# A change to a kernel

A Trainium2 kernel in Tile for eight cores. Each change is traced through the code before it is run; then its result is given, and at the end why.

## The inputs

From the reference program:

~~~python
kernel_name = 'mk_macaron_d1_jaxref_r8_d07b52'
~~~

The reference program's inputs, by name, type and shape, before any split over the cores:

~~~text
L0_attn_x: bfloat16 [4, 1024, 128]
L0_attn_w_qkv: bfloat16 [128, 384]
L0_attn_w_proj: bfloat16 [128, 128]
L0_ffn_router_w: bfloat16 [128, 14]
L0_ffn_rms_w: bfloat16 [14, 128]
L0_ffn_w1: bfloat16 [14, 128, 256]
L0_ffn_w2: bfloat16 [14, 256, 128]
L0_ffn_rms_w_s: bfloat16 [2, 128]
L0_ffn_w1_s: bfloat16 [2, 128, 256]
L0_ffn_w2_s: bfloat16 [2, 256, 128]
~~~

## The kernel

This version passes the check below. Lines that stand in the diff are not repeated here, as marked.

~~~python
import math
import ml_dtypes
import numpy as np
import concourse.bass as bass
from concourse import mybir
from concourse.libnrt import PhysicalAddress, get_dma_mask_from_physical, logical_to_physical_core_id
F32 = mybir.dt.float32
BF16 = mybir.dt.bfloat16
U32 = mybir.dt.uint32
ACT = mybir.ActivationFunctionType
ALU = mybir.AluOpType
AX = mybir.AxisListType
EPS = 1e-5
RMS_EPS = 1.1920929e-07
GATE_EPS = 1e-9
NODE = 128
CHIP = 8
H, DH = 16, 8
SCALE = DH ** -0.5
def input_shard_spec():
    return {"L0_attn_x": (("core_a", "core_b"), None, None)}
def _bf(a):
    return np.asarray(a, np.float32).astype(ml_dtypes.bfloat16)
def _split3(v):
    v = np.asarray(v, np.float64)
    hi = _bf(v).astype(np.float64)
    mid = _bf(v - hi).astype(np.float64)
    lo = _bf(v - hi - mid).astype(np.float64)
    return hi, mid, lo
def _tables():
    slopes = np.array([2.0 ** (-0.5 * (i + 1)) for i in range(H)]) / SCALE
    hi, mid, lo = _split3(slopes)
    kc = np.zeros((2, 128, 8, 2, 64), np.float32)
    qc = np.zeros((2, 128, 512), np.float32)
    mk = np.zeros((2, 128, 64), np.float32)
    sc = np.zeros((128, 8), np.float32)
    u = np.arange(512)
    for par in range(2):
        tok_own = 2 * u + par
        tok_peer = 2 * u + 1 - par
        for r in range(4):
            for s, tok in enumerate((tok_own, tok_peer)):
                t2 = tok.reshape(8, 64)
                for j in range(3):
                    kc[par, 32 * r + 8 + j, :, s, :] = 8 * (t2 // 8)
                    kc[par, 32 * r + 11 + j, :, s, :] = t2 % 8
            for j in range(2):
                qc[par, 32 * r + 14 + j] = 128 * (u // 64) + 64
        w = np.arange(64)
        ktok = np.concatenate([2 * w + par, 2 * w + 1 - par])
        qtok = 2 * w + par
        mk[par] = (ktok[:, None] <= qtok[None, :])
    for g in range(4):
        for r in range(4):
            h = 4 * g + r
            for j in range(2):
                sc[32 * r + 8 + 3 * j, g] = hi[h]
                sc[32 * r + 9 + 3 * j, g] = mid[h]
                sc[32 * r + 10 + 3 * j, g] = lo[h]
                sc[32 * r + 14 + j, 4 + g] = -(hi, mid)[j][h]
    return kc.reshape(2, 128, 1024), qc, mk, sc
def kernel(tc, ins, outs):
    nc = tc.nc
    x_in = ins["L0_attn_x"]
    out = outs[0]
    kc_np, qc_np, mk_np, sc_np = _tables()
    kc_d = nc.inline_tensor(_bf(kc_np), name="kc_tab")
    qc_d = nc.inline_tensor(_bf(qc_np), name="qc_tab")
    mk_d = nc.inline_tensor(_bf(mk_np), name="mk_tab")
    sc_d = nc.inline_tensor(sc_np, name="sc_tab")
    idf_d = nc.inline_tensor(np.eye(128, dtype=np.float32), name="idf_tab")
    idb_d = nc.inline_tensor(_bf(np.eye(128)), name="idb_tab")
    misc_np = np.zeros((128, 24), np.float32)
# ... lines 74 to 80 stand in the diff
        tc.sbuf_pool(name="big", bufs=1) as bp,
        tc.sbuf_pool(name="work", bufs=2) as wp,
# ... lines 83 to 91 stand in the diff
        nc.sync.dma_start(xt[:], xv[bass.ds(par, 1)].squeeze(0))
        rms_b = cp.tile([16, 128], BF16, name="rms_b")
        nc.scalar.dma_start(rms_b[0:2, :], ins["L0_ffn_rms_w_s"][:])
        nc.scalar.dma_start(rms_b[2:16, :], ins["L0_ffn_rms_w"][:])
        idb = cp.tile([128, 128], BF16, name="idb")
        nc.scalar.dma_start(idb[:], idb_d[:])
        w1 = bp.tile([128, 16, 256], BF16, name="w1")
        w2 = bp.tile([128, 16, 2, 128], BF16, name="w2")
        nc.scalar.dma_start(w1[:, 0:2], ins["L0_ffn_w1_s"][:].rearrange("e d f -> d e f"))
        misc = cp.tile([128, 24], F32, name="misc")
        nc.scalar.dma_start(misc[:], misc_d[:])
        idf = cp.tile([128, 128], F32, name="idf")
        nc.scalar.dma_start(idf[:], idf_d[:])
        nc.sync.dma_start(w1[:, 2:6], ins["L0_ffn_w1"][0:4].rearrange("e d f -> d e f"))
        rw_b = cp.tile([128, 14], BF16, name="rw_b")
        nc.scalar.dma_start(rw_b[:], ins["L0_ffn_router_w"][:])
        nc.scalar.dma_start(w2[:, 0:2], ins["L0_ffn_w2_s"][:].rearrange("e (p c) d -> p e c d", c=2))
        for a, b in ((4, 10), (10, 14)):
            nc.sync.dma_start(w1[:, 2 + a:2 + b], ins["L0_ffn_w1"][a:b].rearrange("e d f -> d e f"))
        for a, b in ((0, 4), (4, 10), (10, 14)):
            nc.sync.dma_start(w2[:, 2 + a:2 + b], ins["L0_ffn_w2"][a:b].rearrange("e (p c) d -> p e c d", c=2))
        wqkv = bp.tile([128, 3, 4, 4, 8], BF16, name="wqkv")
        nc.sync.dma_start(wqkv[:], ins["L0_attn_w_qkv"][:].rearrange("d (t g r k) -> d t g r k", t=3, g=4, r=4))
        wpj = bp.tile([128, 128], BF16, name="wpj")
        nc.sync.dma_start(wpj[:], ins["L0_attn_w_proj"][:])
        kc = bp.tile([128, 2, 512], BF16, name="kc")
        nc.sync.dma_start(kc[:], kc_d[:].rearrange("two p (s n) -> two p s n", s=2)[bass.ds(par, 1)].squeeze(0))
        qc = bp.tile([128, 512], BF16, name="qc")
        nc.sync.dma_start(qc[:], qc_d[:][bass.ds(par, 1)].squeeze(0))
        mk = cp.tile([128, 64], BF16, name="mk")
        nc.sync.dma_start(mk[:], mk_d[:][bass.ds(par, 1)].squeeze(0))
        sc = cp.tile([128, 8], F32, name="sc")
        nc.sync.dma_start(sc[:], sc_d[:])
        warm = cp.tile([128, 512], BF16, name="warm")
        nc.vector.memset(warm[:], 0.0)
# ... lines 127 to 135 stand in the diff
        wqa = bp.tile([128, 2, 4, 4, 32], BF16, name="wqa")
        vaug = bp.tile([128, 8, 16, 32], BF16, name="vaug")
        hown = bp.tile([128, 2, 256], BF16, name="hown")
        hpeer = bp.tile([128, 2, 256], BF16, name="hpeer")
        kaug = [bp.tile([128, 2, 512], BF16, name="kaug%d" % g) for g in range(4)]
        qaug = [bp.tile([128, 512], BF16, name="qaug%d" % g) for g in range(4)]
# ... lines 142 to 256 stand in the diff
                for e in range(2):
# ... lines 258 to 287 stand in the diff
            for t in range(2):
                nc.vector.tensor_scalar(hn[:, t], x1[:, 2 * s + t], mv[:, t, 0:1], rs[:, t:t + 1], ALU.subtract, ALU.mult)
                nc.tensor.transpose(tp[:, 128 * t:128 * t + 128], hn[:, t], idb[:])
            yield
            nc.vector.tensor_copy(hown[:, s], tp[:])
        def phys(logical):
            return logical_to_physical_core_id(logical, 0, trn_type="TRN2")
        def engines(src, dst, n, skip=0):
            free = get_dma_mask_from_physical(src, dst)
            got = [e for e in range(16) if free >> e & 1][skip:skip + n]
            assert len(got) == n, (src, dst, free)
            return sum(1 << e for e in got)
        def send_peer(cc, s):
            for arm in tc.SwitchCoreId([mybir.EngineType.Pool], n=NODE):
                me = arm.pa.phys
                base = arm.logical - arm.logical % CHIP
                peer = phys(base + ((arm.logical % CHIP) ^ 1))
                pa = PhysicalAddress.from_phys(peer)
                cc.remote_dma(
                    hpeer[:, s], hown[:, s], remote_sem=cc.sems[s], pid=pa.pnc, routing_id=pa.rid,
                    dma_engine_mask=engines(me, peer, 8),
                )
            cc.wait_inc(cc.sems[s], 8, acquire=[hpeer[:, s]])
        def send_root(cc, s, fin):
            for arm in tc.SwitchCoreId([mybir.EngineType.Pool], n=NODE):
                me = arm.pa.phys
                rank = arm.logical % CHIP
                root = phys(arm.logical - rank)
                pa = PhysicalAddress.from_phys(root)
                for t in range(2):
                    cc.remote_dma(
                        obuf[:, 2 * s + t, rank // 2, rank % 2], fin[:, t], remote_sem=cc.sems[2 + s], pid=pa.pnc, routing_id=pa.rid,
                        dma_engine_mask=engines(me, root, 4, 4 * t),
                    )
                if rank == 0:
                    cc.wait_inc(cc.sems[2 + s], 64, acquire=[obuf[:, 2 * s:2 * s + 2]])
        def ho(s):
            return hown[:, s].rearrange("p (a n) -> p a n", a=4)
        def hp(s):
            return hpeer[:, s].rearrange("p (a n) -> p a n", a=4)
        def do_q(s, g):
            qp = pm.tile([128, 256], F32, name="qp", tag="m")
            nc.tensor.matmul(qp[:], wqa[:, 0, g].rearrange("d r k -> d (r k)"), hown[:, s], start=True, stop=True)
            nc.vector.scalar_tensor_tensor(qaug[g][:, 256 * s:256 * s + 256], qp[:], sc[:, g:g + 1], qc[:, 256 * s:256 * s + 256], ALU.add, ALU.add)
        def do_k(s, g):
            kp = pm.tile([128, 4, 2, 64], F32, name="kp", tag="m")
            wk = wqa[:, 1, g].rearrange("d r k -> d (r k)")
            nc.tensor.matmul(kp[:, :, 0], wk, ho(s), start=True, stop=True)
            nc.tensor.matmul(kp[:, :, 1], wk, hp(s), start=True, stop=True)
            nc.vector.scalar_tensor_tensor(kaug[g][:, s], kp[:].rearrange("p a b n -> p (a b n)"), sc[:, 4 + g:5 + g], kc[:, s], ALU.add, ALU.add)
        def do_v(s):
            wv = wqkv[:, 2].rearrange("d g r k -> d (g r k)")
            vp = pm.tile([128, 4, 16, 8], F32, name="vp", tag="m")
            for i, hx in enumerate((ho(s), hp(s))):
                for b in range(4):
                    nc.tensor.matmul(vp[64 * i:64 * i + 64, b].rearrange("p h k -> p (h k)"), hx[:, b], wv, start=True, stop=True, tile_position=(0, 64 * i))
            nc.vector.tensor_copy(vaug[:, 4 * s:4 * s + 4, :, 0:8].rearrange("p b h k -> p (b h) k"), vp[:].rearrange("p b h k -> p (b h) k"))
        def g_qk(s, gs, first_v=False):
            for n, g in enumerate(gs):
                if not (s and g < 0):
                    do_k(s, g)
                yield
                if first_v and n == 0:
                    do_v(s)
                    yield
        def g_q(s, gs):
            for g in gs:
                do_q(s, g)
                yield
        def s_units(s, gs):
            b = 4 * s
            units = []
            for g in gs:
                for rp in range(2):
                    if s:
                        units.append((rp, 512, [(g, 0, 0, 256, 0), (g, 1, 0, 256, 256)], False))
                        units.append((rp, 512, [(g, 2, 0, 256, 0), (g, 3, 0, 256, 256)], False))
                    units.append((rp, 512, [
                        (g, b, 0, 256, 192), (g, b + 3, 192, 64, 0), (g, b + 2, 128, 64, 64), (g, b + 1, 64, 64, 128),
                        (g, b + 2, 192, 64, 448)], True))
            for rp in range(2):
                units.append((rp, 256, [(gs[0], b + 1, 128, 128, 0), (gs[1], b + 1, 128, 128, 128)], False))
            return units
        def attention(hooks):
            units = []
            for s in range(2):
                for gs in ((0, 1), (2, 3)):
                    us = s_units(s, gs)
                    for n, u in enumerate(us):
                        units.append((s, gs, n, len(us), u))
            accs = {}
            done = {}
            seen = set()
# ... lines 381 to 389 stand in the diff
                        nc.tensor.matmul(
                            accs[(s, g)][32 * r:32 * r + 32, q0:q0 + w], vaug[:, kb, 4 * g + r], P[:, i, o:o + w],
                            start=(s, g, r) not in seen, stop=(n >= tot - 2),
                            tile_position=(0, 32 * r), skip_group_check=True,
                        )
                        seen.add((s, g, r))
# ... lines 396 to 405 stand in the diff
                    for j in range(2):
                        r = 2 * rp + j
                        ks = kaug[g][32 * r:32 * r + 16, kb // 4, 128 * (kb % 4):128 * (kb % 4) + 128]
                        nc.tensor.matmul(
                            S[:, j, o:o + w], ks, qaug[g][32 * r:32 * r + 16, 256 * s + q0:256 * s + q0 + w],
                            start=True, stop=True, tile_position=(32 * r, 0),
                        )
                P = pp_.tile([128, 2, 512], BF16, name="P")
                nc.scalar.activation(P[:, :, 0:wid], S[:, :, 0:wid], ACT.Exp, scale=SCALE)
                if masked:
# ... lines 416 to 444 stand in the diff
            pp = pm.tile([128, 2, 128], F32, name="pp", tag="m")
            for t in range(2):
                nc.tensor.matmul(pp[:, t], oT[:, t], wpj[:], start=True, stop=True)
            nc.vector.tensor_tensor(x2[:, 2 * s:2 * s + 2], pp[:], x1[:, 2 * s:2 * s + 2], ALU.add)
            yield
        def chain(*gens):
            for g in gens:
                yield from g
        nc.gpsimd.memset(obuf[:], 0.0)
        ov = out[:].rearrange("b (t p q) d -> p t b (q d)", t=4, q=2)
        ENG = {mybir.EngineType.Activation, mybir.EngineType.PE, mybir.EngineType.DVE}
# ... lines 456 to 586 stand in the diff
                    else:
                        lag = min(n - 6, 5)
                    while len(held) > lag:
                        flush(held.pop(0))
                    if n < 8:
                        next(f, None)
                while held:
                    flush(held.pop(0))
            for s in range(2):
                send_root(cc, s, fin[s])
                for t in range(2 * s, 2 * s + 2):
                    nc.sync.dma_start(ov[:, t], obuf[:, t].rearrange("p b q d -> p b (q d)"))
~~~

## The check

Each version is built for the chip and then run in the instruction-level simulator with its race detector on. The run must end, and the outputs must be finite and agree with the reference within bounds. A version can fail by a data race, a semaphore race, a deadlock, NaN or inf, wrong values, a read of memory that it has not written, or a refusal by the build. The simulator fills memory that was never written with NaN and refuses most reads of bytes that still belong to an earlier tile. Tile gives a tile its slot at its first write; tiles of one tag take their slots in the order in which the code first writes them, while other ready work may be reordered; a deadlock over slots is found when the kernel is built.

## Change 1, to the kernel above

~~~diff
--- before.py
+++ after.py
@@ -74,7 +74,7 @@
     misc_np[:, 0:14] = np.arange(14)[None, :]
     misc_np[:, 16:20] = -0.5
     misc_d = nc.inline_tensor(misc_np, name="misc_tab")
-    gd = [nc.dram_tensor("gates_dram%d" % s, [14, 256], BF16) for s in range(4)]
+    gd = [nc.dram_tensor("gates_dram%d" % s, [14, n], BF16) for s, n in enumerate((512, 256, 256))]
     par = nc.sync.partition_id() % 2
     with (
         tc.sbuf_pool(name="const", bufs=1) as cp,
@@ -83,9 +83,9 @@
         tc.sbuf_pool(name="abuf", bufs=14) as ap_,
         tc.sbuf_pool(name="gbuf", bufs=4) as gp_,
         tc.sbuf_pool(name="pbuf", bufs=6) as pp_,
-        tc.psum_pool(name="pz", bufs=2) as pz,
-        tc.psum_pool(name="pacc", bufs=2) as pacc,
-        tc.psum_pool(name="pm", bufs=2) as pm,
+        tc.psum_pool(name="pz", bufs=3) as pz,
+        tc.psum_pool(name="pacc", bufs=1) as pacc,
+        tc.psum_pool(name="pm", bufs=1) as pm,
     ):
         xt = bp.tile([128, 4, 128], BF16, name="xt")
         xv = x_in[0].rearrange("(t p two) d -> two p t d", two=2, p=128)
@@ -127,9 +127,10 @@
         tl = cp.tile([128, 8], F32, name="tl")
         nc.vector.memset(tl[:], 0.0)
         nc.scalar.activation(tl[:], tl[:], ACT.Silu)
-        for _ in range(14):
-            wz = pz.tile([128, 512], F32, name="wz", tag="z")
-            nc.tensor.matmul(wz[:], warm[:, 0:128], warm[:], start=True, stop=True)
+        def warmup(n):
+            for _ in range(n):
+                wz = pz.tile([128, 512], F32, name="wz", tag="z")
+                nc.tensor.matmul(wz[:], warm[:, 0:128], warm[:], start=True, stop=True)
         rw32 = cp.tile([128, 14], F32, name="rw32")
         rmsT = cp.tile([128, 16], F32, name="rmsT")
         w1s = bp.tile([128, 16, 256], BF16, name="w1s")
@@ -142,115 +143,119 @@
         x1 = bp.tile([128, 4, 128], F32, name="x1")
         x2 = bp.tile([128, 4, 128], F32, name="x2")
         obuf = bp.tile([128, 4, 4, 2, 128], BF16, name="obuf")
-        neg = misc[:, 16:18]
         def prep_w1(e, eng):
             eng.tensor_scalar(w1s[:, e], w1[:, e], rmsT[:, e:e + 1], None, ALU.mult)
-        def ln_stats(src, s):
-            mv = wp.tile([128, 2, 2], F32, name="mv")
-            st = wp.tile([128, 2, 6], F32, name="st")
-            for t in range(2):
-                nc.vector.bn_stats(st[:, t], src[:, 2 * s + t])
-            for t in range(2):
+        def ln_stats(src, n):
+            mv = wp.tile([128, n, 2], F32, name="mv%d" % n)
+            st = wp.tile([128, n, 6], F32, name="st%d" % n)
+            for t in range(n):
+                nc.vector.bn_stats(st[:, t], src[:, t])
+            for t in range(n):
                 nc.vector.bn_aggr(mv[:, t], st[:, t])
             return mv
         class Pre:
             pass
-        def g_norm(p, src, s):
-            mv = ln_stats(src, s)
-            ab = wp.tile([128, 2, 2], F32, name="ab")
+        def g_norm(p, src, n, h32_eng):
+            mv = ln_stats(src, n)
+            ab = wp.tile([128, 2, n], F32, name="ab%d" % n)
             nc.vector.tensor_scalar(ab[:, 1], mv[:, :, 1], 1.0 + RMS_EPS, RMS_EPS * EPS, ALU.mult, ALU.add)
-            pw = wp.tile([128, 2, 2], F32, name="pw")
-            nc.gpsimd.tensor_tensor(pw[:, 1], ab[:, 1], neg, ALU.pow)
+            pw = wp.tile([128, 2, n], F32, name="pw%d" % n)
+            nc.gpsimd.tensor_tensor(pw[:, 1], ab[:, 1], misc[:, 16:16 + n], ALU.pow)
             nc.vector.tensor_scalar(ab[:, 0], mv[:, :, 1], EPS, None, ALU.add)
-            nc.gpsimd.tensor_tensor(pw[:, 0], ab[:, 0], neg, ALU.pow)
-            yield
-            xs = wp.tile([128, 2, 128], F32, name="xs")
-            tp = pm.tile([128, 2, 128], F32, name="tp", tag="m")
-            for t in range(2):
-                nc.vector.tensor_scalar(xs[:, t], src[:, 2 * s + t], mv[:, t, 0:1], pw[:, 1, t:t + 1], ALU.subtract, ALU.mult)
+            nc.gpsimd.tensor_tensor(pw[:, 0], ab[:, 0], misc[:, 16:16 + n], ALU.pow)
+            yield
+            xs = wp.tile([128, n, 128], F32, name="xs%d" % n)
+            tp = pm.tile([128, n, 128], F32, name="tp%d" % n, tag="m")
+            for t in range(n):
+                nc.vector.tensor_scalar(xs[:, t], src[:, t], mv[:, t, 0:1], pw[:, 1, t:t + 1], ALU.subtract, ALU.mult)
                 nc.tensor.transpose(tp[:, t], xs[:, t], idf[:])
             yield
-            p.h16 = wp.tile([128, 256], BF16, name="h16")
-            nc.vector.tensor_copy(p.h16[:], tp[:])
-            yield
-            p.h32 = wp.tile([128, 256], F32, name="h32")
-            nc.vector.tensor_copy(p.h32[:], tp[:])
-            p.ir = wp.tile([128, 2], F32, name="ir")
+            h16 = wp.tile([128, 128 * n], BF16, name="h16_%d" % n)
+            p.h16 = [h16[:, 256 * i:256 * i + 256] for i in range(n // 2)]
+            tpf = tp[:].rearrange("p t n -> p (t n)")
+            for i in range(n // 2):
+                nc.vector.tensor_copy(p.h16[i], tpf[:, 256 * i:256 * i + 256])
+            yield
+            p.h32 = wp.tile([128, 128 * n], F32, name="h32_%d" % n)
+            if h32_eng is nc.scalar:
+                nc.scalar.activation(p.h32[:], tpf, ACT.Copy)
+            else:
+                nc.vector.tensor_copy(p.h32[:], tpf)
+            p.ir = wp.tile([128, n], F32, name="ir%d" % n)
             nc.vector.tensor_tensor(p.ir[:], pw[:, 0], ab[:, 1], ALU.mult)
             nc.vector.tensor_tensor(p.ir[:], p.ir[:], pw[:, 1], ALU.mult)
-        def g_gates(p, dram):
-            lp = pm.tile([128, 2, 14], F32, name="lp", tag="m")
-            for t in range(2):
+        def g_gates(p, n, dram):
+            W = lambda shape, dt, name: wp.tile(shape, dt, name="%s_%d" % (name, n))
+            lp = pm.tile([128, n, 14], F32, name="lp%d" % n, tag="m")
+            for t in range(n):
                 nc.tensor.matmul(lp[:, t], p.h32[:, 128 * t:128 * t + 128], rw32[:], start=True, stop=True)
-            lg = wp.tile([128, 2, 14], F32, name="lg")
-            nc.vector.tensor_tensor(lg[:], lp[:], p.ir[:].unsqueeze(2).to_broadcast([128, 2, 14]), ALU.mult)
-            m8 = wp.tile([128, 2, 8], F32, name="m8")
-            i8 = wp.tile([128, 2, 8], U32, name="i8")
-            for t in range(2):
+            lg = W([128, n, 14], F32, "lg")
+            nc.vector.tensor_tensor(lg[:], lp[:], p.ir[:].unsqueeze(2).to_broadcast([128, n, 14]), ALU.mult)
+            m8 = W([128, n, 8], F32, "m8")
+            i8 = W([128, n, 8], U32, "i8")
+            for t in range(n):
                 nc.vector.max(m8[:, t], lg[:, t])
-            ee = wp.tile([128, 2, 2, 14], F32, name="ee")
-            d = wp.tile([128, 2, 14], F32, name="d")
-            nc.vector.tensor_tensor(d[:], lg[:], m8[:, :, 0:1].to_broadcast([128, 2, 14]), ALU.subtract)
-            for t in range(2):
+            ee = W([128, n, 2, 14], F32, "ee")
+            d = W([128, n, 14], F32, "d")
+            nc.vector.tensor_tensor(d[:], lg[:], m8[:, :, 0:1].to_broadcast([128, n, 14]), ALU.subtract)
+            for t in range(n):
                 nc.vector.max_index(i8[:, t], m8[:, t], lg[:, t])
-            idx = wp.tile([128, 2, 2], F32, name="idx")
+            yield
+            th = W([128, n, 14], F32, "th")
+            nc.scalar.activation(th[:], d[:], ACT.Tanh, scale=0.5)
+            idx = W([128, n, 2], F32, "idx")
             nc.vector.tensor_copy(idx[:], i8[:, :, 0:2])
-            io = misc[:, 0:14].unsqueeze(1).to_broadcast([128, 2, 14])
-            o1 = wp.tile([128, 2, 14], F32, name="o1")
-            o2 = wp.tile([128, 2, 14], F32, name="o2")
-            nc.vector.tensor_tensor(o1[:], io, idx[:, :, 0:1].to_broadcast([128, 2, 14]), ALU.is_equal)
-            nc.vector.tensor_tensor(o2[:], io, idx[:, :, 1:2].to_broadcast([128, 2, 14]), ALU.is_equal)
+            io = misc[:, 0:14].unsqueeze(1).to_broadcast([128, n, 14])
+            o1 = W([128, n, 14], F32, "o1")
+            o2 = W([128, n, 14], F32, "o2")
+            nc.vector.tensor_tensor(o1[:], io, idx[:, :, 0:1].to_broadcast([128, n, 14]), ALU.is_equal)
+            nc.vector.tensor_tensor(o2[:], io, idx[:, :, 1:2].to_broadcast([128, n, 14]), ALU.is_equal)
+            yield
+            nc.vector.tensor_scalar(th[:], th[:], -1.0, 1.0, ALU.mult, ALU.add)
             nc.vector.tensor_tensor(o1[:], o1[:], o2[:], ALU.add)
-            yield
-            th = wp.tile([128, 2, 14], F32, name="th")
-            nc.scalar.activation(th[:], d[:], ACT.Tanh, scale=0.5)
-            yield
-            nc.vector.tensor_scalar(th[:], th[:], -1.0, 1.0, ALU.mult, ALU.add)
-            rc = wp.tile([128, 2, 14], F32, name="rc")
+            rc = W([128, n, 14], F32, "rc")
             nc.vector.reciprocal(rc[:], th[:])
-            nc.vector.tensor_scalar(ee[:, 0], rc[:], 2.0, -1.0, ALU.mult, ALU.add)
-            nc.vector.tensor_tensor(ee[:, 1], ee[:, 0], o1[:], ALU.mult)
-            sm = wp.tile([128, 2, 2], F32, name="sm")
+            nc.vector.tensor_scalar(ee[:, :, 0], rc[:], 2.0, -1.0, ALU.mult, ALU.add)
+            nc.vector.tensor_tensor(ee[:, :, 1], ee[:, :, 0], o1[:], ALU.mult)
+            sm = W([128, n, 2], F32, "sm")
             nc.vector.tensor_reduce(sm[:], ee[:], AX.X, ALU.add)
-            dn = wp.tile([128, 2], F32, name="dn")
-            nc.vector.scalar_tensor_tensor(dn[:], sm[:, 0], GATE_EPS, sm[:, 1], ALU.mult, ALU.add)
+            dn = W([128, n], F32, "dn")
+            nc.vector.scalar_tensor_tensor(dn[:], sm[:, :, 0], GATE_EPS, sm[:, :, 1], ALU.mult, ALU.add)
             nc.vector.reciprocal(dn[:], dn[:])
-            if dram is None:
-                nc.vector.tensor_scalar(dn[:], dn[:], 0.5, None, ALU.mult)
-            p.gt = wp.tile([128, 2, 14], F32, name="gt")
-            nc.vector.tensor_tensor(p.gt[:], ee[:, 1], dn[:].unsqueeze(2).to_broadcast([128, 2, 14]), ALU.mult)
-            if dram is None:
-                return
-            gp = pm.tile([14, 2, 128], F32, name="gp", tag="m")
-            for t in range(2):
-                nc.tensor.transpose(gp[:, t], p.gt[:, t], idf[:])
-            yield
-            gT = wp.tile([14, 256], BF16, name="gT")
+            gt = W([128, n, 14], F32, "gt")
+            nc.vector.tensor_tensor(gt[:], ee[:, :, 1], dn[:].unsqueeze(2).to_broadcast([128, n, 14]), ALU.mult)
+            gp = pm.tile([14, n, 128], F32, name="gp%d" % n, tag="m")
+            for t in range(n):
+                nc.tensor.transpose(gp[:, t], gt[:, t], idf[:])
+            yield
+            gT = W([14, 128 * n], BF16, "gT")
             nc.vector.tensor_copy(gT[:], gp[:])
             nc.sync.dma_start(dram[:], gT[:])
-            p.G = wp.tile([128, 14, 256], BF16, name="G")
-            nc.sync.dma_start(p.G[:, 0:6], dram[0:6].partition_broadcast(128))
-            nc.sync.dma_start(p.G[:, 6:14], dram[6:14].partition_broadcast(128))
+            G = W([128, n // 2, 14, 256], BF16, "G")
+            for i in range(n // 2):
+                nc.sync.dma_start(G[:, i, 0:6], dram[0:6, 256 * i:256 * i + 256].partition_broadcast(128))
+                nc.sync.dma_start(G[:, i, 6:14], dram[6:14, 256 * i:256 * i + 256].partition_broadcast(128))
+            p.G = [G[:, i] for i in range(n // 2)]
         def run(*gens):
             for g in gens:
                 for _ in g:
                     pass
         def new_y():
-            return pacc.tile([128, 2, 128], F32, name="y", tag="acc")
-        def u_z(k, p):
+            return pacc.tile([128, 2, 2, 128], F32, name="y", tag="acc")
+        def u_z(k, h16):
             z = pz.tile([128, 2, 2, 256], F32, name="z", tag="z")
             for e in range(2):
                 for c in range(2):
-                    nc.tensor.matmul(z[:, e, c], w1s[:, 2 * k + e, c::2], p.h16[:], start=True, stop=True)
+                    nc.tensor.matmul(z[:, e, c], w1s[:, 2 * k + e, c::2], h16, start=True, stop=True)
             a = ap_.tile([128, 2, 2, 256], BF16, name="a")
             nc.scalar.activation(a[:], z[:], ACT.Silu)
             return a
-        def u_gate(k, p, a):
+        def u_gate(k, G, a, eng):
             if k == 0:
                 return a
             a2 = gp_.tile([128, 2, 2, 256], BF16, name="a2")
-            gv = p.G[:, 2 * k - 2:2 * k].unsqueeze(2).to_broadcast([128, 2, 2, 256])
-            nc.vector.tensor_tensor(a2[:], a[:], gv, ALU.mult)
+            gv = G[:, 2 * k - 2:2 * k].unsqueeze(2).to_broadcast([128, 2, 2, 256])
+            eng.tensor_tensor(a2[:], a[:], gv, ALU.mult)
             return a2
         def u_y(k, a, y):
             for t in range(2):
@@ -258,30 +263,15 @@
                     for c in range(2):
                         nc.tensor.matmul(
                             y[:, t], a[:, e, c, 128 * t:128 * t + 128], w2[:, 2 * k + e, c],
-                            start=(k == 0 and t == 0 and e == 0 and c == 0), stop=(k == 7 and e == 1 and c == 1),
+                            start=(k == 0 and e == 0 and c == 0), stop=(k == 7 and e == 1 and c == 1),
                             skip_group_check=True,
                         )
-        def u_post(k, a, p, dst):
-            ye = pacc.tile([128, 2, 2, 128], F32, name="ye", tag="acc")
-            for t in range(2):
-                for e in range(2):
-                    for c in range(2):
-                        nc.tensor.matmul(
-                            ye[:, t, e], a[:, e, c, 128 * t:128 * t + 128], w2[:, 2 * k + e, c],
-                            start=(t == 0 and e == 0 and c == 0), stop=(c == 1), skip_group_check=True,
-                        )
-            return ye
-        def u_acc(k, ye, p, dst):
-            for t in range(2):
-                for e in range(2):
-                    g = 2 * k - 2 + e
-                    nc.vector.scalar_tensor_tensor(dst[:, t], ye[:, t, e], p.gt[:, t, g:g + 1], dst[:, t], ALU.mult, ALU.add)
         def g_attn_h(s):
-            mv = ln_stats(x1, s)
+            mv = ln_stats(x1[:, 2 * s:2 * s + 2], 2)
             va = wp.tile([128, 2], F32, name="va")
             nc.vector.tensor_scalar(va[:], mv[:, :, 1], EPS, None, ALU.add)
             rs = wp.tile([128, 2], F32, name="rs")
-            nc.gpsimd.tensor_tensor(rs[:], va[:], neg, ALU.pow)
+            nc.gpsimd.tensor_tensor(rs[:], va[:], misc[:, 16:18], ALU.pow)
             yield
             hn = wp.tile([128, 2, 128], BF16, name="hn")
             tp = pm.tile([128, 256], BF16, name="tpb", tag="m")
@@ -381,9 +371,10 @@
             pend = []
             def pv(item):
                 s, gs, n, tot, (rp, wid, pieces, masked), P = item
-                for g in gs:
-                    if (s, g) not in accs:
-                        accs[(s, g)] = pacc.tile([128, 256], F32, name="acc", tag="acc")
+                if (s, gs[0]) not in accs:
+                    pair = pacc.tile([128, 2, 256], F32, name="acc", tag="acc")
+                    for n2, g in enumerate(gs):
+                        accs[(s, g)] = pair[:, n2]
                 for g, kb, q0, w, o in pieces:
                     for i in range(2):
                         r = 2 * rp + i
@@ -396,10 +387,9 @@
                 if n == tot - 1:
                     for g in gs:
                         ab = wp.tile([128, 256], BF16, name="accs%d" % g)
-                        nc.vector.tensor_copy(ab[:], accs[(s, g)][:])
+                        nc.vector.tensor_copy(ab[:], accs[(s, g)])
                         done[(s, g)] = ab
             for i, (s, gs, n, tot, u) in enumerate(units):
-                hooks(i, done)
                 rp, wid, pieces, masked = u
                 S = pz.tile([128, 2, 512], F32, name="S", tag="z")
                 for g, kb, q0, w, o in pieces:
@@ -416,29 +406,26 @@
                     v = P[:, :, 0:256].rearrange("p i (a n) -> p i a n", a=4)
                     nc.vector.tensor_tensor(v, v, mk[:].unsqueeze(1).unsqueeze(1).to_broadcast([128, 2, 4, 64]), ALU.mult)
                 pend.append((s, gs, n, tot, u, P))
-                if len(pend) > 2:
+                hooks(i, done)
+                if len(pend) > 3:
                     pv(pend.pop(0))
             while pend:
                 pv(pend.pop(0))
             return done
         def g_out(s, done):
-            tps = []
+            tp = pm.tile([128, 2, 16, 32], BF16, name="otp", tag="m")
             for t in range(2):
-                tp = pm.tile([128, 16, 32], BF16, name="otp", tag="m")
                 for g in range(4):
-                    nc.tensor.transpose(tp[:, 4 * g:4 * g + 4].rearrange("p r k -> p (r k)"), done[(s, g)][:, 128 * t:128 * t + 128], idb[:])
-                tps.append(tp)
-            os_ = []
-            for t in range(2):
-                rec = wp.tile([128, 16, 1], F32, name="rec")
-                nc.vector.reciprocal(rec[:], tps[t][:, :, 8:9])
-                o_ = wp.tile([128, 16, 8], BF16, name="o_")
-                nc.vector.tensor_tensor(o_[:], tps[t][:, :, 0:8], rec[:].to_broadcast([128, 16, 8]), ALU.mult)
-                os_.append(o_)
+                    nc.tensor.transpose(tp[:, t, 4 * g:4 * g + 4].rearrange("p r k -> p (r k)"), done[(s, g)][:, 128 * t:128 * t + 128], idb[:])
+            rec = wp.tile([128, 2, 16, 1], F32, name="rec")
+            nc.vector.reciprocal(rec[:], tp[:, :, :, 8:9])
+            o_ = wp.tile([128, 2, 16, 8], BF16, name="o_")
+            nc.vector.tensor_tensor(o_[:], tp[:, :, :, 0:8], rec[:].to_broadcast([128, 2, 16, 8]), ALU.mult)
+            os_ = [o_[:, 0], o_[:, 1]]
             yield
             tq = pm.tile([128, 2, 128], BF16, name="tq", tag="m")
             for t in range(2):
-                nc.tensor.transpose(tq[:, t], os_[t][:].rearrange("p h k -> p (h k)"), idb[:])
+                nc.tensor.transpose(tq[:, t], os_[t].rearrange("p h k -> p (h k)"), idb[:])
             oT = wp.tile([128, 2, 128], BF16, name="oT")
             nc.vector.tensor_copy(oT[:], tq[:])
             yield
@@ -456,131 +443,111 @@
         with tc.collective(
             replica_groups=[list(range(8))], shared_outs=[hpeer[:], obuf[:]], sems=4,
         ) as cc:
-            PA, PB = Pre(), Pre()
+            p = Pre()
             with tc.manual_schedule(engines=ENG):
+                warmup(8)
                 rmp = pm.tile([128, 16], BF16, name="rmp", tag="m")
                 nc.tensor.transpose(rmp[:], rms_b[:], idb[0:16, 0:16])
+                warmup(5)
                 nc.vector.tensor_copy(rmsT[:], rmp[:])
-                nA, nB = g_norm(PA, xt, 0), g_norm(PB, xt, 1)
-                next(nA)
-                prep_w1(0, nc.vector)
-                prep_w1(1, nc.vector)
-                next(nB)
-                next(nA)
-                next(nA)
+                for e in range(4):
+                    nc.scalar.activation(w1s[:, e], w1[:, e], ACT.Copy, scale=rmsT[:, e:e + 1])
+                nn = g_norm(p, xt, 4, nc.scalar)
+                next(nn)
+                next(nn)
+                next(nn)
                 a = {}
-                a[0] = u_z(0, PA)
-                run(nA)
-                prep_w1(2, nc.vector)
-                prep_w1(3, nc.vector)
+                seq = [(s, k) for s in range(2) for k in range(8)]
+                def z_next():
+                    s, k = seq[len(a)]
+                    a[(s, k)] = u_z(k, p.h16[s])
+                z_next()
+                run(nn)
                 nc.vector.tensor_copy(rw32[:], rw_b[:])
-                a[1] = u_z(1, PA)
-                gA = g_gates(PA, None)
-                next(gA)
-                next(nB)
-                prep_w1(4, nc.vector)
-                prep_w1(5, nc.vector)
-                a[2] = u_z(2, PA)
-                next(gA)
-                next(nB)
-                run(nB)
-                prep_w1(6, nc.vector)
-                prep_w1(7, nc.vector)
+                gg = g_gates(p, 4, gd[0])
+                next(gg)
+                z_next()
+                for e in range(4, 8):
+                    prep_w1(e, nc.vector)
                 for e in range(8, 16):
                     prep_w1(e, nc.gpsimd)
-                y = new_y()
-                u_y(0, a[0], y)
-                a[3] = u_z(3, PA)
-                run(gA)
-                nc.vector.scalar_tensor_tensor(x1[:, 0:2], y[:], 0.5, xt[:, 0:2], ALU.mult, ALU.add)
-                ye = {1: u_post(1, a[1], PA, None)}
-                u_acc(1, ye[1], PA, x1[:, 0:2])
-                a[4] = u_z(4, PA)
-                gB = g_gates(PB, gd[1])
-                next(gB)
-                ye[2] = u_post(2, a[2], PA, None)
-                u_acc(2, ye[2], PA, x1[:, 0:2])
-                a[5] = u_z(5, PA)
-                next(gB)
-                ye[3] = u_post(3, a[3], PA, None)
-                a[6] = u_z(6, PA)
-                next(gB)
-                u_acc(3, ye[3], PA, x1[:, 0:2])
-                run(gB)
-                ye[4] = u_post(4, a[4], PA, None)
-                u_acc(4, ye[4], PA, x1[:, 0:2])
-                a[7] = u_z(7, PA)
-                b = {}
-                for k in (5, 6, 7):
-                    ye[k] = u_post(k, a[k], PA, None)
-                    u_acc(k, ye[k], PA, x1[:, 0:2])
-                    b[k - 5] = u_z(k - 5, PB)
+                next(gg)
+                z_next()
+                next(gg)
+                run(gg)
+                y = [None, None]
+                def y_one(s, k):
+                    if k == 0:
+                        y[s] = yy[:, s]
+                    eng = nc.vector
+                    u_y(k, u_gate(k, None if k == 0 else p.G[s], a[(s, k)], eng), y[s])
+                yy = new_y()
+                z_next()
+                y_one(0, 0)
+                while len(a) < 10:
+                    z_next()
+                y_one(1, 0)
+                for k in range(1, 8):
+                    y_one(0, k)
+                    if len(a) < 16:
+                        z_next()
                 nc.gpsimd.memset(wqa[:], 0.0)
                 for t in range(2):
                     nc.gpsimd.tensor_copy(wqa[:, t, :, :, 0:8], wqkv[:, t])
                 hA = g_attn_h(0)
+                nc.vector.scalar_tensor_tensor(x1[:, 0:2], y[0], 0.5, xt[:, 0:2], ALU.mult, ALU.add)
+                y_one(1, 1)
                 next(hA)
-                y = new_y()
-                u_y(0, b[0], y)
-                b[3] = u_z(3, PB)
+                y_one(1, 2)
                 next(hA)
+                y_one(1, 3)
                 run(hA)
-                b[4] = u_z(4, PB)
             send_peer(cc, 0)
             with tc.manual_schedule(engines=ENG):
                 nc.gpsimd.memset(vaug[:], 1.0)
-                for k in range(1, 4):
-                    u_y(k, u_gate(k, PB, b[k]), y)
-                    if k + 4 < 8:
-                        b[k + 4] = u_z(k + 4, PB)
-                    do_q(0, k - 1)
-                do_q(0, 3)
+                for k in range(4, 8):
+                    y_one(1, k)
+                    do_q(0, k - 4)
+                nc.vector.scalar_tensor_tensor(x1[:, 2:4], y[1], 0.5, xt[:, 2:4], ALU.mult, ALU.add)
+                hB = g_attn_h(1)
+                next(hB)
                 do_k(0, 0)
-                u_y(4, u_gate(4, PB, b[4]), y)
+                next(hB)
                 do_v(0)
-                u_y(5, u_gate(5, PB, b[5]), y)
+                run(hB)
                 do_k(0, 1)
-                for k in range(6, 8):
-                    u_y(k, u_gate(k, PB, b[k]), y)
-                nc.vector.scalar_tensor_tensor(x1[:, 2:4], y[:], 0.5, xt[:, 2:4], ALU.mult, ALU.add)
-                run(g_attn_h(1))
             send_peer(cc, 1)
             with tc.manual_schedule(engines=ENG):
                 p0, p1 = Pre(), Pre()
-                todo = {}
                 state = {}
                 def hooks(i, done):
-                    if i == 1:
-                        do_k(0, 2)
-                    elif i == 2:
-                        do_k(0, 3)
-                    elif 5 <= i < 9:
-                        do_q(1, i - 5)
-                    elif i == 9:
+                    if i < 2:
+                        do_k(0, 2 + i)
+                    elif 3 <= i < 7:
+                        do_q(1, i - 3)
+                    elif i == 8:
                         do_v(1)
-                    elif 10 <= i < 14:
-                        do_k(1, i - 10)
-                    elif i == 15:
-                        state["f"] = chain(g_out(0, done), g_norm(p0, x2, 0), iter([None]), g_gates(p0, gd[2]))
+                    elif 9 <= i < 13:
+                        do_k(1, i - 9)
+                    elif i == 16:
+                        state["f"] = chain(g_out(0, done), g_norm(p0, x2[:, 0:2], 2, nc.vector), iter([None]), g_gates(p0, 2, gd[1]))
                     if "f" in state:
                         next(state["f"], None)
                 done = attention(hooks)
                 run(state["f"])
-                f = chain(g_out(1, done), g_norm(p1, x2, 1), g_gates(p1, gd[3]))
+                f = chain(g_out(1, done), g_norm(p1, x2[:, 2:4], 2, nc.vector), g_gates(p1, 2, gd[2]))
                 fin = [wp.tile([128, 2, 128], BF16, name="fin") for _ in range(2)]
-                seq = [(0, k) for k in range(8)] + [(1, k) for k in range(8)]
-                ys = [None, None]
+                y2 = new_y()
                 P2 = (p0, p1)
                 held = []
                 def flush(item):
-                    s, k, a = item
-                    if ys[s] is None:
-                        ys[s] = new_y()
-                    u_y(k, u_gate(k, P2[s], a), ys[s])
+                    s, k, a_ = item
+                    G = None if k == 0 else P2[s].G[0]
+                    u_y(k, u_gate(k, G, a_, nc.vector), y2[:, s])
                     if k == 7:
-                        nc.vector.scalar_tensor_tensor(fin[s][:], ys[s][:], 0.5, x2[:, 2 * s:2 * s + 2], ALU.mult, ALU.add)
+                        nc.vector.scalar_tensor_tensor(fin[s][:], y2[:, s], 0.5, x2[:, 2 * s:2 * s + 2], ALU.mult, ALU.add)
                 for n, (s, k) in enumerate(seq):
-                    held.append((s, k, u_z(k, P2[s])))
+                    held.append((s, k, u_z(k, P2[s].h16[0])))
                     next(f, None)
                     if n < 8:
                         lag = 2
~~~

### Trace

1. Hunks in order.
- `gd`: three DRAM tables, widths 512, 256, 256.
- Pools: `pz` 2→3 bufs, `pacc` 2→1, `pm` 2→1.
- `warmup(n)` replaces the loop of 14, on tag "z".
- `ln_stats`, `g_norm`, `g_gates` take a tile count n; names carry n; `tp4`, `lp4`, `gp4` use tag "m".
- `new_y`: `[128, 2, 2, 128]`, holding both halves s in one tile of tag "acc".
- `u_y`: `start` loses its `t == 0` term. `u_post` and `u_acc` go.
- `pv`: the two g of a pair share one `[128, 2, 256]` tile.
- `hooks` moves after the activation; pend depth goes 2→3.
- `g_out`: one `otp` for both t.
- Driver: new order of z, y, gates, `hA`, `hB`, hooks and the last FFN.

2. Does PSUM fit? `z` is 2·2·256·4 = 4096 bytes, two banks, and `S` is 2·512·4 = 4096, also two. So `pz` takes 6 banks. `pacc` takes 1 (`y` 2·2·128·4 = 2048 bytes; `acc` 2·256·4 = 2048). `pm` takes 1 (`tp4` 4·128·4 = 2048, `kp` 2048, `vp` 2048, `otp` 2·16·32·2 = 2048). 6+1+1 = 8 banks, exactly what exists.

3. First block, tag "m" with one slot. `rmp` is written by the transpose and read by the copy to `rmsT`. Then `tp4` is written in the second `next(nn)`, read by the `h16` copies in the third, and last read by the ACT copy to `h32` in `run(nn)`. Between these only `z_next()` runs, on tag "z". `lp4` comes after, read at once by `lg`. `gp4` is written in the third `next(gg)` and read in `run(gg)`, with nothing on "m" between. This block needs one slot only.

4. Slots of `a` (14 bufs). Three z calls precede `run(gg)`, a fourth follows, `y_one(0, 0)` frees one, and the loop goes to 10: nine live. `y_one(1, 0)` reads index 8, already made. Then k = 1..6 each free one and make one, to 16; k = 7 only frees. Fourteen slots suffice.

5. Gate shapes: `ee[:, :, 0]` and `ee[:, :, 1]` fill `[128, n, 2, 14]`, the reduction over X gives `sm` `[128, n, 2]`, and `dn` reads `sm[:, :, 0]` and `sm[:, :, 1]`. The new axis order is consistent. `misc[:, 16:20]` is -0.5, so n = 4 exponents exist.

6. Is one `start` per t legal in the shared `y` bank? `u_y` loops t outermost: at k=0, t=0 the group starts and accumulates four products; then t=1, e=0, c=0 has `start` true again. The Trainium skill's PSUM page says a first matmul clears the written-bits of the whole 2 KiB bank across its quadrants. All of `yy` lies in one bank, so t=0's bits fall. `y_one(1, 0)` then starts twice more, before `y_one(0, 1)`. At k=1, s=0, t=0, e=0, c=0 runs without `start` on a clear bit and overwrites: the k=0 sum, the shared experts, is lost. s=0 loses both t; s=1 loses t=0. Finite but wrong sums follow if the kernel runs. `skip_group_check=True` stands on these matmuls.

7. Same question for `pv`: `start=(s, g, r) not in seen`, with g=0 and g=1 now in one bank and r picking the quadrant. Units of gs[0] come first, then gs[1] starts in the same quadrants and clears gs[0]'s bits. The last two units hold `(gs[0], b + 1, 128, 128, 0)`, which writes columns 128..255 of gs[0] without `start`: an overwrite. A second source of wrong attention values.

8. Do the `hA` steps need two "m" slots? `g_attn_h` stops after `rs`, then after both transposes into `tpb`, then copies `tpb` to `hown`. Between the second `next(hA)` and `run(hA)` stands only `y_one(1, 3)`, on tag "acc" and `gp_`. One slot is enough.

9. Now `hB`: `next(hB)`, `do_k(0, 0)`, `next(hB)`, `do_v(0)`, `run(hB)`. The first `next` reaches the yield after `rs`. `do_k` writes `kp` and reads it at once into `kaug`, so it is free afterwards. The second `next` writes `tpb`, tag "m", and yields with `tpb` unread. `do_v(0)` then first writes `vp`, tag "m", by `nc.tensor.matmul(vp[64 * i:64 * i + 64, b]...`. The only slot still belongs to `tpb`.

10. What frees it? `tpb`'s last reader is `nc.vector.tensor_copy(hown[:, s], tp[:])`, reached only in `run(hB)`. On VectorE, the instruction written before it is `do_v`'s `nc.vector.tensor_copy(vaug[:, 4 * s:4 * s + 4, :, 0:8]...`, which needs `vp`. So `vp`'s write waits for the `hown` copy; the `hown` copy stands behind the `vaug` copy on one queue; the `vaug` copy waits for `vp`. That is a cycle, provided the written VectorE order holds.

11. Does it hold? The block is `with tc.manual_schedule(engines=ENG)`, and `ENG` names Activation, PE and DVE. By its name this fixes those engines to the order written; its definition is not printed. Were VectorE free to take the ready `hown` copy early, the slot would free and the cycle would vanish. With `pm` at two bufs `vp` would have had the other slot. The VectorE queue itself is strict FIFO according to the Trainium skill.

12. Remaining "m" use. Hooks i = 0..12 call `do_k`, `do_q`, `do_v`, each written and read on the spot. The chain begins at i = 16, after the last `do_k`, so `tp2`, `lp2`, `gp2` have the slot alone. The second chain begins after `run(state["f"])`. It takes nine yields plus an end; 16 `next` calls over n < 8 cover that, and `p1.h16` exists at the sixth, before n = 8.

13. Tag "acc", one slot: `yy` is last read by the `x1[:, 2:4]` update before attention; each pair is copied at `n == tot - 1` before the next pair's first write; `y2` follows all of them. In order, no cycle.

14. Weighing: step 10 is a slot cycle met when the kernel is built, resting on `manual_schedule` keeping written order. Steps 6 and 7 give wrong values on any schedule that runs, and rank first only if VectorE may be reordered. The forecast is a deadlock over the single `pm` slot at `do_v(0)` between `next(hB)` and `run(hB)`; wrong values are the second choice.

Verdict before the run: it deadlocks (chance of passing: 3 in 100).

### Result

The version deadlocked.

~~~text
concourse.bass_interp.DeadlockException: Deadlock detected!
Tile vp_778 (needed by I-779, InstMatmult from kernel.py::333) is waiting for a slot of tag 'm' of pool 'pm' (bufs=1); all of that tag's slots are held by tpb_773.
If the tiles on a line above must be live at the same time, raise bufs= for their tag or give some of them another tag.
Core 0, ins I-780, InstMatmult from kernel.py::333 deadlocked waiting for instruction I-779, InstMatmult from kernel.py::333 to start in instruction I-780
Core 0, ins I-781, InstMatmult from kernel.py::333 deadlocked waiting for instruction I-779, InstMatmult from kernel.py::333 to start in instruction I-781
Core 0, ins I-783, InstMatmult from kernel.py::333 deadlocked waiting for instruction I-782, InstMatmult from kernels/tile_own_6
~~~

## Trying a fix

Steps 9 to 11 found this: `vp_778` of I-779 is `do_v(0)`'s tile, and `tpb_773`, written by the second `next(hB)`, holds the one "m" slot. `run(hB)` must precede `do_v(0)`. Steps 6 and 7 name the value faults hidden behind it, mended here too.

~~~diff
--- before.py
+++ after.py
@@ -258,5 +258,5 @@
             eng.tensor_tensor(a2[:], a[:], gv, ALU.mult)
             return a2
-        def u_y(k, a, y):
+        def u_y(k, a, y, s):
             for t in range(2):
                 for e in range(2):
@@ -264,5 +264,5 @@
                         nc.tensor.matmul(
                             y[:, t], a[:, e, c, 128 * t:128 * t + 128], w2[:, 2 * k + e, c],
-                            start=(k == 0 and e == 0 and c == 0), stop=(k == 7 and e == 1 and c == 1),
+                            start=(s == 0 and k == 0 and t == 0 and e == 0 and c == 0), stop=(k == 7 and e == 1 and c == 1),
                             skip_group_check=True,
                         )
@@ -381,8 +381,8 @@
                         nc.tensor.matmul(
                             accs[(s, g)][32 * r:32 * r + 32, q0:q0 + w], vaug[:, kb, 4 * g + r], P[:, i, o:o + w],
-                            start=(s, g, r) not in seen, stop=(n >= tot - 2),
+                            start=(s, gs, r) not in seen, stop=(n >= tot - 2),
                             tile_position=(0, 32 * r), skip_group_check=True,
                         )
-                        seen.add((s, g, r))
+                        seen.add((s, gs, r))
                 if n == tot - 1:
                     for g in gs:
@@ -481,5 +481,5 @@
                         y[s] = yy[:, s]
                     eng = nc.vector
-                    u_y(k, u_gate(k, None if k == 0 else p.G[s], a[(s, k)], eng), y[s])
+                    u_y(k, u_gate(k, None if k == 0 else p.G[s], a[(s, k)], eng), y[s], s)
                 yy = new_y()
                 z_next()
@@ -514,6 +514,6 @@
                 do_k(0, 0)
                 next(hB)
+                run(hB)
                 do_v(0)
-                run(hB)
                 do_k(0, 1)
             send_peer(cc, 1)
@@ -544,5 +544,5 @@
                     s, k, a_ = item
                     G = None if k == 0 else P2[s].G[0]
-                    u_y(k, u_gate(k, G, a_, nc.vector), y2[:, s])
+                    u_y(k, u_gate(k, G, a_, nc.vector), y2[:, s], s)
                     if k == 7:
                         nc.vector.scalar_tensor_tensor(fin[s][:], y2[:, s], 0.5, x2[:, 2 * s:2 * s + 2], ALU.mult, ALU.add)
~~~

`tpb` is read before `vp` is written, so the slot frees in queue order; no other "m" tile stays unread across another's first write. Each shared bank now gets one start per quadrant, on its first matmul: `y_one(0, 0)`, flush of (0, 0), and the first piece of each pair. Later columns find clear bits and overwrite. No tile or byte is added. The left-out lines and the bounds remain a moderate risk. Chance of passing: 84 in 100.

The patched version passed the check.

The run confirms that the patched version builds and its values agree; it was not run on a chip. The patch cures the fault. It gives up `do_v(0)` between the transposes into `tpb` and the copy to `hown`. The try says that `run(hB)` must precede `do_v(0)`; that is one order that works. Writing `do_v(0)` before the second `next(hB)` would also keep `vp` from needing the slot while `tpb` is unread; no run tried it. The `start` edits were tested only together with the move, so no run shows that the check needs them.

## Why change 1 failed

The rule is that, on a one-buf tag, the last use of the tile that holds the slot must not wait, directly or through engines that keep written order, for the next tile of that tag to be written. The one slot comes from the message; the late reader comes from the code, and the VectorE link follows from the written order if `manual_schedule` keeps it. The move of `run(hB)` puts the `hown` copy before the `vaug` copy, and the deadlock is gone; the `start` edits change no slot and no order. Before the change `pm` had two bufs, and `run(g_attn_h(1))` ran unbroken.

On a chip. The build stops while the instructions are being ordered, so no program exists and nothing reaches a chip.

The trace in hindsight. The forecast before the first run was right. Step 10 decided it, and steps 9 and 11 hold with it. Step 11 rests on the meaning of `manual_schedule`, which is not printed; the result fits written order being kept there. Steps 6 and 7, on the extra `start` flags in a shared bank, follow from the written-bits rule, but no run had those flags past the deadlock. The patched version does not have them: `s == 0 and k == 0 and t == 0` starts `yy` and `y2` once each, and `(s, gs, r) not in seen` starts each attention pair once per quadrant.

To carry over. When a pool tag is cut to one buf, check every generator that yields between writing a tile of that tag and its last read: if the gap first-writes another tile of the tag, that last read must not stand, on an engine held to written order, behind an instruction that needs the new tile, whether directly or through another engine. With more bufs the same holds once as many unread tiles as there are bufs hold the slots.
